# A change to a kernel

A Trainium2 kernel in raw Bass. Each change is traced through the code before it is run; then its result is given, and at the end why.

## The kernel

This version passes the check below. Parts that the changes do not touch are left out, as marked.

~~~python
import concourse.bass as bass
from concourse import mybir
from contextlib import ExitStack
P = 128
N, E, D = 6250, 100000, 128
NT = -(-N // P)
NTP = NT + 1
NPAD = NTP * P
EC = -(-E // P)
EPAD = EC * P
H, C, K5, T4 = 4, 32, 5, 4
S = 4
B = 4
U = 2 * B
# ... lines 15 to 22 left out
CLS = 10
HALF = 17
A0, A1 = D + H * K5, D + H
HID = 256
def gnn(nc, x, src, dst, windows, edge_windows, W0, W0T, attI, attJ, probs, importance, bias0,
        Ws, WsT, Wd, WdT, attS, attD, bias1, w1a, b1a, w1b, b1b, w1c, b1c, w2a, b2a, w2b, b2b,
        w3T, out):
    fp32, bf16, i32, u32 = mybir.dt.float32, mybir.dt.bfloat16, mybir.dt.int32, mybir.dt.uint32
    ALU, ACT, AX = mybir.AluOpType, mybir.ActivationFunctionType, mybir.AxisListType
    ds = bass.ds
    V, A, PE, G = nc.vector, nc.scalar, nc.tensor, nc.gpsimd
# ... lines 34 to 39 left out
    tab0_d = dram("table_layer0", [NPAD, T4 * A0], fp32)
# ... lines 41 to 46 left out
    with top:
        def sb(name, shape, dt=fp32, ctx=top):
            return ctx.enter_context(nc.sbuf_tensor(name, shape, dt))
# ... lines 50 to 52 left out
        def sem(name):
            live.append(nc.alloc_semaphore(name=name))
            return live[-1]
# ... lines 56 to 66 left out
        xr = sb("xr", [P, NTP, D])
        ident = sb("ident", [P, P])
        identb = sb("identb", [P, P], bf16)
        nid = sb("nid", [P, NTP], i32)
# ... lines 71 to 80 left out
        with ExitStack() as ph:
            e32 = [sb(f"e32_{w}", [P, EC], i32, ph) for w in "ds"]
            part = [[sb(f"part_{w}{q}", [P, EC], i32, ph) for q in "lh"] for w in "ds"]
            lo = [sb(f"lo_{w}", [P, EC], bf16, ph) for w in "ds"]
            hi = [sb(f"hi_{w}", [P, EC], bf16, ph) for w in "ds"]
# ... lines 86 to 144 left out
            def _(sp):
                for w, e in enumerate((dst, src)):
                    sp.dma_start(e32[w][:, :], e).then_inc(edges_in[w], 16)
                sp.wait_ge(consts, 1)
                for s in range(S):
                    for r in range(NPAD // P):
                        sp.dma_start(sum_d[s][r * P:(r + 1) * P, :], zeros[:, 0:D]).then_inc(zeroed, 16)
                sp.wait_ge(perm_out, 16 * NT)
                sp.dma_start(permrec[:, 0:NT, :],
                             perm_d[0:NT * P, :].rearrange("(j p) w -> p j w", p=P)).then_inc(perm_in, 16)
                sp.wait_ge(items_ok, 1)
                sp.dma_start(item_d.rearrange("(p c) w -> p c w", p=P), items[:, :, :]).then_inc(items_out, 16)
                sp.wait_ge(items_out, 16)
                sp.wait_ge(zeroed, 16 * S * (NPAD // P))
            @block.gpsimd
            def _(pool):
                G.memset(zeros[:, :], 0.0).then_inc(consts, 1)
                G.memset(cones[:, :], 1.0).then_inc(cst2, 1)
                G.memset(zerob[:, :], 0.0).then_inc(cst2, 1)
                G.memset(ones[:, :], 1.0).then_inc(cst2, 1)
                G.memset(ident[:, :], 0.0).then_inc(cst2, 1)
                G.memset(strict[:, :], 0.0).then_inc(cst2, 1)
                G.memset(lower[:, :], 1.0).then_inc(cst2, 1)
# ... lines 168 to 176 left out
                G.iota(nnum[:, :], [[P, NT]], base=0, channel_multiplier=1).then_inc(cst2, 1)
# ... lines 178 to 188 left out
                for j in range(NT):
                    G.indirect_dma_start(out=perm_d, out_offset=bass.IndirectOffsetOnAxis(ap=ranki[:, j:j + 1], axis=0),
                                         in_=noderec[:, j, :], in_offset=None).then_inc(perm_out, 16)
                pool.wait_ge(perm_ok, 1)
                G.partition_all_reduce(dmax[:, :], degI[:, :], P, bass.bass_isa.ReduceOp.max).then_inc(dmax_ok, 1)
            @block.vector
            def _(dve):
# ... lines 196 to 243 left out
                for q in range(CL // CLS):
                    dve.wait_ge(cls_cnt, q + 1)
                    for w, t in enumerate((behind, of_cls)):
                        last = V.tensor_copy(flat(t[:, q * CLS:(q + 1) * CLS, :]), cnt[q % 2][w][:, 0:CLS * NT])
                    last.then_inc(cls_use, 1)
# ... lines 249 to 296 left out
            def _(pe):
                for c in counted:
                    pe.sem_inc(c, 1)
                pe.wait_ge(cst2, 16)
                for w in range(2):
                    PE.matmul(hist[w][:, 0:NT], zerob[:, :], zerob[:, 0:NT], start=True, stop=False)
                    with pe.Fori(0, STEPS) as i:
                        for v in range(2):
                            pe.wait_ge(onehot[v], i + 1 + w * STEPS)
                            for t in range(HALF):
                                last = PE.matmul(hist[w][:, 0:NT], oneL[v][:, t, :], oneH[v][:, t, :],
                                                 start=False, stop=False)
                            last.then_inc(counted[v], 1)
                    last = PE.matmul(hist[w][:, 0:NT], zerob[:, :], zerob[:, 0:NT], start=False, stop=True)
                last.then_inc(hist_done, 1)
                pe.wait_ge(degs, 1)
                PE.matmul(pre[:, 0:NT], strict[:, :], degIn[:, :], start=True, stop=True)
                PE.matmul(pre[:, NT:2 * NT], ones[:, :], degIn[:, :], start=True, stop=True).then_inc(prefix, 1)
                pe.wait_ge(cls_ok, 1)
                for q in range(CL // CLS):
# ... lines 317 to 320 left out
                    PE.matmul(cnt[q % 2][1][:, 0:CLS * NT], onesb[:, :], c, start=True, stop=True).then_inc(cls_cnt, 1)
        def turns(eng):
            return eng.value_load(trips[0:1, 0:1], min_val=1, max_val=GMAX // U - 3)
        with ExitStack() as ph:
# ... lines 325 to 354 left out
            def serve(eng, b, gate):
                def fetch(i):
# ... lines 357 to 360 left out
                    eng.sem_inc(gate, 1)
# ... lines 362 to 378 left out
                eng.sem_inc(gate, 1)
            @block.sync
            def _(sp):
                serve(sp, 0, gate3)
            @block.scalar
            def _(act):
                serve(act, 1, gate2)
            @block.gpsimd
            def _(pool):
                n = turns(pool) + 1
                with pool.Fori(0, n) as i:
                    for b in range(2):
                        pool.wait_ge(win_ok[b], i + 1)
                        pool.sem_inc(gate, 1)
                        for u in range(B):
                            G.indirect_dma_start(out=we[b][:, u, :], out_offset=None, in_=windows,
                                                 in_offset=bass.IndirectOffsetOnAxis(ap=win[b][:, u:u + 1], axis=0)
                                                 ).then_inc(win_in[b], 16)
            @block.vector
            def _(dve):
# ... lines 399 to 404 left out
                for c in jk_used:
                    dve.sem_inc(c, 1)
# ... lines 407 to 445 left out
                with dve.Fori(0, n) as i:
# ... lines 447 to 452 left out
        rhs0i = sb("rhs0i", [P, T4, H * K5])
        rhs1 = sb("rhs1", [P, 3, D + 2 * H])
# ... lines 455 to 457 left out
        with ExitStack() as ph:
# ... lines 459 to 461 left out
            aI = sb("aI", [P, H * K5], fp32, ph)
            aJ = sb("aJ", [P, H * K5], fp32, ph)
            aS = sb("aS", [P, 3, H], fp32, ph)
            aD = sb("aD", [P, 3, H], fp32, ph)
            pk = sb("pk", [P, K5], fp32, ph)
            sm = sb("sm", [P, 2], fp32, ph)
# ... lines 468 to 474 stand in the diff
            block = ph.enter_context(nc.Block())
            @block.sync
            def _(sp):
                sp.dma_start(pk[:, :], probs.partition_broadcast(P)).then_inc(probs_in, 16)
                for to, frm in ((wT[:, :, :], W0T), (wsT[:, :, :], WsT), (wdT[:, :, :], WdT),
                                (aI[:, :], attI), (aJ[:, :], attJ), (aS[:, :, :], attS), (aD[:, :, :], attD),
                                (rhs0[:, :, 0:D], W0), (rhs1[:, :, 0:D], Ws),
                                (impt[:, :], importance.partition_broadcast(P)),
                                (bias[:, 0, :], bias0.partition_broadcast(P)),
# ... lines 484 to 496 stand in the diff
                for t in range(T4):
                    PE.matmul(wps[:, t * 40:t * 40 + 20], wT[:, t, :], aJ[:, :], start=True, stop=True)
                    PE.matmul(wps[:, t * 40 + 20:t * 40 + 40], wT[:, t, :], aI[:, :], start=True, stop=True)
                for l in range(3):
                    PE.matmul(wps[:, 160 + 8 * l:164 + 8 * l], wsT[:, l, :], aS[:, l, :], start=True, stop=True)
                    last = PE.matmul(wps[:, 164 + 8 * l:168 + 8 * l], wdT[:, l, :], aD[:, l, :], start=True, stop=True)
                last.then_inc(wp, 1)
            @block.scalar
            def _(act):
                act.wait_ge(mx, 1)
                A.activation(soft[:, :], pk[:, :], ACT.Exp).then_inc(ex, 1)
            @block.vector
            def _(dve):
# ... lines 510 to 517 left out
                dve.drain()
                V.tensor_scalar(soft[:, :], soft[:, :], sm[:, 1:2], None, ALU.mult)
                dve.wait_ge(wp, 1)
                v = wps[:, 0:160].rearrange("p (t w) -> p t w", t=T4)
# ... lines 522 to 528 stand in the diff
                tps = [pb(f"tps_{tag}{v}", [P, 512], fp32, ph) for v in range(2)]
                banks = max(p[0] for p in pieces) + 1
                mps = [[pb(f"mps_{tag}{v}{b}", [P, 512], fp32, ph) for b in range(banks)] for v in range(2)]
                fetched = sem(f"tile_copied_{tag}")
                turned = sem(f"tile_transposed_{tag}")
                stored = sem(f"transpose_stored_{tag}")
# ... lines 535 to 554 stand in the diff
                        pe.sem_inc(c, 1)
                    with pe.Fori(0, NTP // 2) as i:
                        for v in range(2):
                            pe.wait_ge(fetched, i * 2 + v + 1)
                            pe.wait_ge(stored, i * 2 + 1)
                            PE.transpose(tps[v][:, 0:P], hc[v][:, :], ident[:, :]).then_inc(turned, 1)
                        for v in range(2):
                            pe.wait_ge(stored, i * 2 + v + 2)
                            pe.wait_ge(staged, i * 2 + 1)
                            for b, a, z, op, _ in pieces:
                                last = PE.matmul(mps[v][b][:, a:z], ht[v][:, :], op, start=True, stop=True)
                            last.then_inc(mult, 1)
                @block.vector
                def _(dve):
                    for c in (staged,):
                        dve.sem_inc(c, 1)
                    with dve.Fori(0, NTP // 2) as i:
                        for v in range(2):
                            dve.wait_ge(mult, i * 2 + v + 2)
                            for b, a, z, _, to in pieces:
                                for lo_, hi_, dest in to:
                                    last = V.tensor_copy(dest(i * 2 + v), mps[v][b][:, lo_:hi_])
# ... lines 577 to 582 stand in the diff
                            ap=nid[:, j:j + 1].bitcast(u32), axis=0), in_=stage[:, j, :], in_offset=None
                        ).then_inc(rows_out, 16)
                    pool.wait_ge(rows_out, 16 * NTP)
        def attention(tag, T, table, own, acc, g, prod, zt):
            L = T * H
            ZW = H * K5 if T > 1 else H
            OW = T * ZW
            with ExitStack() as ph:
                rec = [sb(f"rec_{tag}{b}", [P, B, REC], i32, ph) for b in range(2)]
                if T > 1:
                    idx = [sb(f"idx_{tag}{b}", [P, B, S], i32, ph) for b in range(2)]
                    mask = [sb(f"mask_{tag}{b}", [P, B * S, T], fp32, ph) for b in range(2)]
                    al = sb(f"al_{tag}", [P, B * S, H], fp32, ph)
# ... lines 596 to 600 left out
                item_max = sb(f"item_max_{tag}", [P, L, B + 1], fp32, ph)
                run_max = sb(f"run_max_{tag}", [P, L, B + 1], fp32, ph)
                shrink_arg = sb(f"shrink_arg_{tag}", [P, 2, L, B + 1], fp32, ph)
# ... lines 604 to 609 stand in the diff
                own_in = [sem(f"own_in_{tag}{b}") for b in range(2)]
                rec_read = [sem(f"rec_read_by_vector_{tag}{b}") for b in range(2)]
                gathered = [sem(f"gathered_{tag}{b}") for b in range(2)]
# ... lines 613 to 618 left out
                summed = sem(f"products_summed_{tag}")
# ... lines 620 to 623 left out
                NREC = 3 if T > 1 else 1
                ahead = T > 1
                block = ph.enter_context(nc.Block())
                @block.sync
                def _(sp):
                    def fetch(i, b):
                        g0 = i * U + b * B
                        sp.wait_ge(rec_read[b], i + 1)
                        sp.dma_start(rec[b][:, :, :], rec_d[ds(g0, B), :, :].rearrange("u p w -> p u w")
                                     ).then_inc(rec_in[b], 16)
                        if T > 1:
                            sp.dma_start(idx[b][:, :, :], rec0_d[ds(g0, B), :, 0:S].rearrange("u p w -> p u w")
                                         ).then_inc(rec_in[b], 16)
                            sp.dma_start(mask[b][:, :, :].rearrange("p (u s) t -> p u (s t)", u=B),
                                         rec0_d[ds(g0, B), :, S:S + S * T].rearrange("u p w -> p u w").bitcast(fp32)
                                         ).then_inc(rec_in[b], 16)
                        sp.wait_ge(rec_in[b], (i + 1) * 16 * NREC)
                        sp.sem_inc(gate_s, 1)
# ... lines 642 to 652 left out
                def _(pool):
                    def gather(i, b):
                        pool.wait_ge(rec_in[b], (i + 1) * 16 * NREC)
                        for u in range(B):
                            pool.wait_ge(prods, (i * 2 + b) * B + u + 1)
                            pool.sem_inc(gate_p, 1)
                            for s in range(S):
                                at = (idx[b][:, u, s:s + 1] if T > 1 else
                                      rec[b][:, u, R_SRC + s:R_SRC + s + 1]).bitcast(u32)
                                G.indirect_dma_start(out=g[b][:, u, s, :], out_offset=None, in_=table,
                                                     in_offset=bass.IndirectOffsetOnAxis(ap=at, axis=0)
# ... lines 664 to 671 left out
                def _(act):
                    def exps(k, b):
                        act.wait_ge(scored, k + 1)
                        A.activation(sc[b][:, :, :, :], sc[b][:, :, :, :], ACT.Exp).then_inc(weighed, 1)
                        act.wait_ge(shr_arg, k + 1)
                        A.activation(shrink[b][:, :, :, :], shrink_arg[:, :, :, :], ACT.Exp).then_inc(shr_ok, 1)
                    def keep(j, z, total):
                        to = acc[:, ds(j, 1), :].rearrange("p a (l c) -> p (a l) c", c=C + 1)
                        A.activation(to[:, :, C], z, ACT.Copy)
                        A.activation(to[:, :, 0:C], total[:, 0:T * D].rearrange("p (l c) -> p l c", c=C),
                                     ACT.Copy).then_inc(kept, 1)
                    act.sem_inc(kept, 2 * B)
                    act.sem_inc(tiles_read, 2)
                    act.sem_inc(shr_ok, 1)
# ... lines 686 to 688 left out
                    with act.Fori(0, n) as i:
                        for b in range(2):
# ... lines 691 to 696 left out
                            A.drain().then_inc(tiles_read, 1)
                            act.wait_ge(z_ok, k + 1)
                            for u in range(B):
                                act.wait_ge(carried, k * B + u + 1)
# ... lines 701 to 712 stand in the diff
                            for u in range(B):
# ... lines 714 to 720 stand in the diff
                                          start=False, stop=True).then_inc(summed, 1)
                @block.vector
                def _(dve):
                    def scores(i, b):
# ... lines 725 to 728 left out
                        if T > 1:
                            for u in range(B):
                                V.tensor_tensor(zt[:, u, :, :].rearrange("p s (t w) -> p s t w", t=T),
                                                bc(ob[b][:, u, :].rearrange("p (t w) -> p t w", t=T), 1, S),
                                                bc(mask[b][:, u * S:(u + 1) * S, :], 3, ZW), ALU.add)
                            dve.drain()
                            V.tensor_reduce(z[:, :, :, :].rearrange("p u s w -> p (u s) w"),
                                            zt[:, :, :, :].rearrange("p u s (t w) -> p (u s) w t", t=T), AX.X, ALU.max)
                            dve.drain()
                        dve.wait_ge(gathered[b], (i + 1) * 16 * S * B)
                        if T > 1:
# ... lines 740 to 746 left out
                        if T > 1:
# ... lines 748 to 752 left out
                            V.tensor_tensor(sc[b][:, :, :, :].rearrange("p u s (t h) -> p (u s) t h", t=T),
                                            bc(al[:, :, :], 2, T), bc(mask[b][:, :, :], 3, H), ALU.add)
                        else:
                            V.tensor_tensor(sc[b][:, :, :, :], z[:, :, :, :],
                                            bc(rec[b][:, :, R_ANY:R_ANY + S].bitcast(fp32), 3, H), ALU.add)
# ... lines 758 to 768 left out
                    def maxima(k, b):
# ... lines 770 to 774 left out
                        V.tensor_tensor(shrink_arg[:, 1, :, 1:B + 1], item_max[:, :, 1:B + 1], run_max[:, :, 1:B + 1],
                                        ALU.subtract)
                        V.tensor_tensor(shrink_arg[:, 0, :, 1:B + 1], run_max[:, :, 0:B], lift[:, :, 1:B + 1], ALU.add)
                        dve.drain()
# ... lines 779 to 799 stand in the diff
                                        bc(shrink[b][:, 0, :, u + 1], 2, C), ALU.mult).then_inc(carried, 1)
                    def weights(k, b):
                        dve.wait_ge(weighed, k + 1)
                        dve.wait_ge(shr_ok, k + 2)
# ... lines 804 to 815 left out
                    for c in rec_read:
                        dve.sem_inc(c, 1)
                    dve.sem_inc(prods, 2 * B)
# ... lines 819 to 824 left out
                    V.memset(sums[1][B - 1][:, :], 0.0)
# ... lines 826 to 829 left out
                    with dve.Fori(0, n) as i:
                        for b in range(2):
                            k = i * 2 + b
                            if not ahead:
                                scores(i, b)
                                maxima(k, b)
                            weights(k, b)
# ... lines 837 to 850 stand in the diff
            root = sem(f"root_{tag}")
            def vector(dve):
                V.tensor_reduce(mean, v, AX.X, ALU.add)
                dve.drain()
# ... lines 855 to 868 left out
            def scalar(act):
                act.wait_ge(half, 1)
                A.activation(var, var, ACT.Sqrt).then_inc(root, 1)
            return vector, scalar
        with ExitStack() as att:
            SUMS0 = NTP * T4 * H * (C + 1)
            ROOM0 = NTP * T4 * A0
            big = sb("big", [P, max(ROOM0, SUMS0 + U * S * A0)], fp32, att)
            own1 = sb("own_layer1", [P, NTP, H], fp32, att)
# ... lines 878 to 880 left out
            stage0 = big[:, 0:ROOM0].rearrange("p (j w) -> p j w", j=NTP)
# ... lines 882 to 889 left out
            def scratch(T):
                hf = flat(h[:, :, :])
                n = S * T * D
                prod = [hf[:, v * n:(v + 1) * n].rearrange("p (s w) -> p s w", s=S) for v in range(2)]
                zt = hf[:, 2 * n:2 * n + B * S * T4 * H * K5].rearrange(
                    "p (u s w) -> p u s w", u=B, s=S) if T > 1 else None
                return prod, zt
            def at0(a, z):
                return lambda t: flat(stage0[:, ds(t, 1), a:z])
            r0 = flat(rhs0[:, :, :])
            own0 = flat(h[:, :, :])[:, 0:NTP * T4 * H * K5].rearrange("p (j w) -> p j w", j=NTP)
            node_table("L0", xr, rhs0,
                       [(0, 0, W2, r0[:, 0:W2], [(0, W2, at0(0, W2))]),
# ... lines 903 to 909 stand in the diff
                def _(sp):
                    sp.dma_start(own0_d, own0).then_inc(own_out, 16)
                    sp.wait_ge(own_out, 16)
                @block.vector
                def _(dve):
                    V.tensor_tensor(xr[:, :, :], xr[:, :, :], bc(bias[:, 0, :], 1, NTP), ALU.add)
                    dve.drain()
                    V.tensor_tensor(xr[:, :, :], xr[:, :, :], stage0[:, :, 0:D], ALU.add)
            L0 = T4 * H
# ... lines 919 to 923 left out
            attention("L0", T4, tab0_d.rearrange("n (t w) -> (n t) w", t=T4), own0_d, acc0, g0, *scratch(T4))
            ln_v, ln_s = normalised(xr[:, :, :], h[:, :, :], mean[:, :], var[:, :], "L0")
            with nc.Block() as block:
                @block.vector
                def _(dve):
# ... lines 929 to 934 left out
                    for t in range(T4):
                        V.tensor_scalar(srun[:, :, t * H:(t + 1) * H], srun[:, :, t * H:(t + 1) * H],
# ... lines 937 to 948 left out
                def _(act):
                    ln_s(act)
# ... lines 951 to 989 left out
                        def _(act):
                            ln_s(act)
                fresh_semaphores()
        with ExitStack() as mlp:
# ... lines 994 to 1005 left out
            with nc.Block() as block:
                @block.sync
                def _(sp):
                    for to, frm in ((w1[:, :, :], w1a), (w2[:, :, :], w1b), (w3[:, :, :], w1c), (w4[:, :, :], w2a),
                                    (w5[:, :, :], w2b), (ba[:, :], b1a), (bb[:, :], b1b),
                                    (bcr[:, :], b1c.partition_broadcast(P)), (b4[:, :], b2a.partition_broadcast(P)),
                                    (b5[:, :], b2b.partition_broadcast(P))):
                        sp.dma_start(to, frm).then_inc(wm_in, 16)
                    sp.wait_ge(wm_in, 160)
# ... lines 1015 to 1018 left out
            with ExitStack() as ph:
# ... lines 1020 to 1039 left out
                turned = sem("edges_transposed_m")
# ... lines 1041 to 1047 left out
                summed = sem("hidden2_summed_m")
# ... lines 1049 to 1052 left out
                def _(sp):
                    def fetch(i, u):
                        sp.wait_ge(rec_free[u], i + 1)
                        sp.dma_start(rec[u][:, :], rec_d[ds(i * U + u, 1), :, :]
                                     .rearrange("a p w -> (a p) w")).then_inc(rec_in[u], 16)
                    n = turns(sp)
                    with sp.Fori(0, n) as i:
                        for u in range(U):
                            fetch(i, u)
                    fetch(n, 0)
                @block.gpsimd
                def _(pool):
                    def gather(i, u):
                        pool.wait_ge(rec_in[u], (i + 1) * 16)
                        pool.wait_ge(turned_x, (i * U + u) * 2 + 2)
                        pool.sem_inc(gate, 1)
# ... lines 1069 to 1072 left out
                        for s in range(S):
                            G.indirect_dma_start(out=gx[u][:, s, :], out_offset=None, in_=tab2_d,
                                                 in_offset=bass.IndirectOffsetOnAxis(
# ... lines 1076 to 1083 left out
                def _(pe):
                    def turn_over(i, u):
# ... lines 1086 to 1088 left out
                        for s in range(S):
                            last = PE.transpose(psE[u % 2][:, s * P:(s + 1) * P], ge[u][:, s, :], ident[:, :])
                        last.then_inc(turned, 1)
                        pe.wait_ge(both1, g * 2 + 2)
                        for f in range(2):
                            for s in range(S):
                                last = PE.transpose(psX[f][:, s * P:(s + 1) * P], gx[u][:, s, f * P:(f + 1) * P],
                                                    ident[:, :])
                            last.then_inc(turned_x, 1)
                    def layer1(i, u):
                        g = i * U + u
                        pe.wait_ge(eT_ok, g + 1 + 2)
                        for f in range(2):
                            pe.wait_ge(both1, g * 2 + f + 1)
                            last = PE.matmul(ps1[f][:, :], w1[:, 1, f * P:(f + 1) * P], eT[u % 2][:, :],
                                             start=True, stop=True)
                            last.then_inc(lin1, 1)
                    def layer2(i, u):
# ... lines 1107 to 1115 left out
                        for f in range(2):
                            for k in range(2):
                                last = PE.matmul(ps2[f][:, :], w2[:, k, f * P:(f + 1) * P], h1[u % 2][k][:, :],
                                                 start=False, stop=(k == 1), skip_group_check=True)
                            last.then_inc(lin2, 1)
                    pe.sem_inc(lin2, 4)
                    pe.sem_inc(turned_x, 2 * U)
# ... lines 1123 to 1131 left out
                def _(act):
                    def store(i, u):
                        g = i * U + u
                        act.wait_ge(turned, g + 1)
                        A.activation(eT[u % 2][:, :], psE[u % 2][:, :], ACT.Copy).then_inc(eT_ok, 1)
                    def relu1(i, u):
                        g = i * U + u
                        act.wait_ge(lin2, g * 2 + 2)
                        for f in range(2):
                            act.wait_ge(both1, g * 2 + f + 3)
                            A.activation(h1[u % 2][f][:, :], h0[f][:, :], ACT.Relu, bias=ba[:, f:f + 1]).then_inc(act1, 1)
                    def relu2(i, u):
                        g = i * U + u
                        for f in range(2):
                            act.wait_ge(summed, g * 2 + f + 1)
# ... lines 1147 to 1149 left out
                    act.sem_inc(eT_ok, 2)
                    act.sem_inc(act2, 2)
                    act.sem_inc(act1, 2)
# ... lines 1153 to 1161 left out
                def _(dve):
# ... lines 1163 to 1176 left out
                    for c in rec_free:
                        dve.sem_inc(c, 1)
                    dve.sem_inc(summed, 2)
                    dve.sem_inc(both1, 2)
# ... lines 1181 to 1186 left out
                    with dve.Fori(0, n) as i:
                        for u in range(U):
# ... lines 1189 to 1192 left out
                            dve.sem_inc(gate_v, 1)
                            j = dve.value_load(rec[u][0:1, R_J:R_J + 1], min_val=0, max_val=NT)
                            for f in range(2):
                                dve.wait_ge(act2, g * 2 + f + 3)
                                V.tensor_reduce(part[f][:, :], h2[f][:, :, :].rearrange("p s n -> p n s"), AX.X, ALU.add
                                                ).then_inc(summed, 1)
                            dve.drain()
                            for f in range(2):
                                t = total[:, ds(j, 1), f, :].rearrange("p a n -> p (a n)")
                                last = V.tensor_tensor(t, t, part[f][:, :], ALU.add)
                            dve.wait_ge(gathered[u], (i + 1) * 16 * (S + 1))
                            dve.sem_inc(gate_v, 1)
                            V.drain().then_inc(rec_free[u], 1)
            with ExitStack() as ph:
# ... lines 1207 to 1220 left out
                fetched = sem("sums_fetched_n")
# ... lines 1222 to 1233 left out
                def _(act):
                    with act.Fori(0, NTP // 2) as i:
                        for v in range(2):
# ... lines 1237 to 1240 left out
                            A.activation(xc[v][:, :], flat(xr[:, ds(t, 1), :]), ACT.Copy).then_inc(fetched, 1)
                        for v in range(2):
                            act.wait_ge(tr1, i * 2 + v + 1)
                            A.activation(kT[v][:, :, :], pT[v][:, 0:3 * P].rearrange("p (a n) -> p a n", a=3),
                                         ACT.Copy).then_inc(st1, 1)
                        for v in range(2):
                            act.wait_ge(tr2, i * 2 + v + 1)
                            A.activation(zT[v][:, :, :], pT[v][:, 0:2 * P].rearrange("p (a n) -> p a n", a=2),
                                         ACT.Copy).then_inc(st2, 1)
                @block.tensor
                def _(pe):
                    for c in (fin,):
                        pe.sem_inc(c, 1)
                    with pe.Fori(0, NTP // 2) as i:
                        for v in range(2):
                            pe.wait_ge(fetched, i * 2 + v + 1)
                            for k in range(2):
                                last = PE.matmul(pA[v][:, 0:HID], su[v][:, k, :], w3[:, k, :], start=(k == 0), stop=(k == 1))
                            last.then_inc(aggp, 1)
                        for v in range(2):
                            pe.wait_ge(agg, i * 2 + v + 1)
                            PE.transpose(pT[v][:, 0:P], xc[v][:, :], ident[:, :])
                            for k in range(2):
                                last = PE.transpose(pT[v][:, (k + 1) * P:(k + 2) * P], ag[v][:, k * P:(k + 1) * P],
                                                    ident[:, :])
                            last.then_inc(tr1, 1)
                        for v in range(2):
                            pe.wait_ge(st1, i * 2 + v + 1)
                            for k in range(3):
                                last = PE.matmul(pZ[v][:, 0:HID], kT[v][:, k, :], w4[:, k, :], start=(k == 0), stop=(k == 2))
                            last.then_inc(lin, 1)
                        for v in range(2):
                            pe.wait_ge(hid, i * 2 + v + 1)
                            for k in range(2):
                                last = PE.transpose(pT[v][:, k * P:(k + 1) * P], zz[v][:, k * P:(k + 1) * P], ident[:, :])
                            last.then_inc(tr2, 1)
                        for v in range(2):
                            pe.wait_ge(st2, i * 2 + v + 1)
                            pe.wait_ge(added, i * 2 + 1)
                            for k in range(2):
                                last = PE.matmul(pO[v][:, 0:D], zT[v][:, k, :], w5[:, k, :], start=(k == 0), stop=(k == 1))
                            last.then_inc(fin, 1)
                @block.vector
                def _(dve):
                    for c in (added,):
                        dve.sem_inc(c, 1)
# ... lines 1287 to 1315 left out
                def _(dve):
                    V.tensor_tensor(xr[:, :, :], xr[:, :, :], bc(b5[:, :], 1, NTP), ALU.add)
                    dve.drain()
                    ln_v(dve)
                @block.scalar
                def _(act):
                    ln_s(act)
        fresh_semaphores()
        with ExitStack() as ph:
# ... lines 1325 to 1357 left out
            with nc.Block() as block:
                @block.sync
                def _(sp):
                    sp.dma_start(w3[:, :], w3T).then_inc(w_in, 16)
                    sp.wait_ge(w_in, 16)
                @block.gpsimd
                def _(pool):
                    for j in range(NTP):
                        G.indirect_dma_start(out=x3_d, out_offset=bass.IndirectOffsetOnAxis(
                            ap=nid[:, j:j + 1].bitcast(u32), axis=0), in_=xr[:, j, :], in_offset=None).then_inc(x_out, 16)
                    pool.wait_ge(blank_ok, 1)
                    for s in range(S):
                        pool.dma_start(sum_d[s][NPAD:ROWS, :], blank[:, :]).then_inc(added[s], 16)
                    pool.wait_ge(x_out, 16 * NTP)
                    for s in range(S):
                        pool.wait_ge(added[s], 16)
                @block.vector
                def _(dve):
                    V.memset(blank[:, :], 0.0).then_inc(blank_ok, 1)
                    V.tensor_scalar(iso[:, :], degO[:, :], 1.0, None, ALU.max).then_inc(deg_ok, 1)
                    V.tensor_scalar(spare[:, :], place[:, :], float(NT * P), None, ALU.add)
                    dve.wait_ge(root, 1)
                    V.reciprocal(iso[:, :], iso[:, :])
                    dve.drain()
                    V.tensor_tensor(h[:, :, :], xr[:, :, :], bc(iso[:, :], 2, D), ALU.mult)
                @block.scalar
                def _(act):
                    act.wait_ge(deg_ok, 1)
                    A.activation(iso[:, :], iso[:, :], ACT.Sqrt).then_inc(root, 1)
            with nc.Block() as block:
                @block.sync
                def _(sp):
                    n = turns(sp)
                    with sp.Fori(0, n) as i:
                        for u in range(U):
                            sp.wait_ge(used, i * U + u + 1)
                            sp.dma_start(rec[u][:, :], rec_d[ds(i * U + u, 1), :, :]
                                         .rearrange("a p w -> (a p) w")).then_inc(rec_in[u], 16)
                @block.tensor
                def _(pe):
                    pe.sem_inc(msg_ps, 2)
                    n = turns(pe)
                    with pe.Fori(0, n) as i:
                        for u in range(U):
                            g, v = i * U + u, u % 2
                            if v == 0:
                                for w in range(2):
                                    pe.wait_ge(spr_ok, g + w + 1)
                                    for s in range(S):
                                        last = PE.transpose(psR[w][:, s * P:(s + 1) * P], spread[w][:, s, :], ident[:, :])
                                    last.then_inc(rows_ok, 1)
# ... lines 1409 to 1411 left out
                            for s in range(S):
                                last = PE.matmul(psM[v][:, s * P:(s + 1) * P], same[v][:, s, :], scaled[v][:, :],
                                                 start=True, stop=True)
                            last.then_inc(msg_ps, 1)
                @block.scalar
                def _(act):
                    act.sem_inc(msg_ok, 2)
                    n = turns(act)
                    with act.Fori(0, n) as i:
                        for u in range(U):
                            g, v = i * U + u, u % 2
                            act.wait_ge(msg_ps, g + 3)
                            act.wait_ge(passed, g * S + 2 * S)
                            A.activation(flat(msg[u][:, :, :]), psM[v][:, :], ACT.Copy).then_inc(msg_ok, 1)
                @block.vector
                def _(dve):
                    dve.sem_inc(used, U)
                    n = turns(dve)
                    with dve.Fori(0, n) as i:
                        for u in range(U):
                            g, v = i * U + u, u % 2
                            if v == 0:
                                for w in range(2):
                                    dve.wait_ge(rec_in[u + w], (i + 1) * 16)
                                    dve.sem_inc(gate_v, 1)
# ... lines 1437 to 1440 left out
                                    V.tensor_copy(scaled[w][:, :], flat(h[:, ds(j, 1), :])).then_inc(sc_ok, 1)
# ... lines 1442 to 1475 left out
            with ExitStack() as fi:
# ... lines 1477 to 1479 left out
                hc = [sb(f"hcf{v}", [P, P], fp32, fi) for v in range(2)]
                ht = [sb(f"htf{v}", [P, P], fp32, fi) for v in range(2)]
# ... lines 1482 to 1490 left out
                fetched = sem("fetched_f")
                turned = sem("turned_f")
                stored = sem("stored_f")
# ... lines 1494 to 1501 left out
                    def _(sp):
                        def rows(t):
                            return t[0:NT * P, :].rearrange("(j p) c -> p j c", p=P)
                        sp.dma_start(xn[:, :, :], rows(x3_d)).then_inc(xn_in, 16)
                        sp.dma_start(q[0][:, :, :], rows(sum_d[0])).then_inc(q_in, 16)
                        for s in range(1, S):
                            if s > 1:
                                sp.wait_ge(q_used, s - 1)
                            sp.dma_start(q[1][:, :, :], rows(sum_d[s])).then_inc(q_in, 16)
                        sp.wait_ge(xn_in, 16)
                    @block.scalar
                    def _(act):
                        A.activation(ison[:, :], degOn[:, :], ACT.Sqrt).then_inc(mroot, 1)
                    @block.vector
                    def _(dve):
                        for s in range(1, S):
                            dve.wait_ge(q_in, 16 * (s + 1))
                            V.tensor_tensor(agg[:, :, :], agg[:, :, :], q[1][:, :, :], ALU.add).then_inc(q_used, 1)
                            dve.drain()
                        dve.wait_ge(mroot, 1)
                        V.reciprocal(ison[:, :], ison[:, :])
                        dve.drain()
                        V.tensor_tensor(agg[:, :, :], agg[:, :, :], bc(ison[:, :], 2, D), ALU.mult)
# ... lines 1525 to 1530 left out
                    def _(act):
                        act.sem_inc(stored, 1)
                        def body(i, vs):
                            for v in vs:
                                act.wait_ge(turned, i * 2 + 1)
                                A.activation(hc[v][:, :], flat(agg[:, ds(i * 2 + v, 1), :]), ACT.Copy).then_inc(fetched, 1)
                            for v in vs:
                                act.wait_ge(turned, i * 2 + v + 2)
                                act.wait_ge(mult, i * 2 + 1)
                                A.activation(ht[v][:, :], pt[v][:, 0:P], ACT.Copy).then_inc(stored, 1)
                        per_tile(act, body)
                    @block.tensor
                    def _(pe):
                        pe.sem_inc(turned, 1)
                        pe.sem_inc(mult, 1)
                        def body(i, vs):
                            for v in vs:
                                pe.wait_ge(fetched, i * 2 + v + 1)
                                pe.wait_ge(stored, i * 2 + 1)
                                PE.transpose(pt[v][:, 0:P], hc[v][:, :], ident[:, :]).then_inc(turned, 1)
                            for v in vs:
                                pe.wait_ge(stored, i * 2 + v + 2)
                                pe.wait_ge(relud, i * 2 + 1)
                                PE.matmul(pm[v][:, 0:D], ht[v][:, :], w3[:, :], start=True, stop=True).then_inc(mult, 1)
                        per_tile(pe, body)
                    @block.vector
                    def _(dve):
                        dve.sem_inc(relud, 1)
                        def body(i, vs):
                            for v in vs:
                                dve.wait_ge(mult, i * 2 + v + 2)
                                x_ = flat(xn[:, ds(i * 2 + v, 1), :])
                                V.scalar_tensor_tensor(x_, pm[v][:, 0:D], 0.0, x_, ALU.max, ALU.add).then_inc(relud, 1)
                        per_tile(dve, body)
# ... lines 1565 to 1567 left out
                    def _(dve):
                        ln_v(dve)
                        V.drain().then_inc(out_ok, 1)
                    @block.scalar
                    def _(act):
                        ln_s(act)
                    @block.sync
                    def _(sp):
                        sp.wait_ge(out_ok, 1)
                        full = N // P
                        sp.dma_start(out[0:full * P, :].rearrange("(j p) c -> p j c", p=P),
                                     xn[:, 0:full, :]).then_inc(out_out, 16)
                        sp.dma_start(out[full * P:N, :], xn[0:N - full * P, full, :]).then_inc(out_out, 16)
                        sp.wait_ge(out_out, 32)
# ... lines 1582 to 1632 left out
    arrays, _ = lay_out(inputs)
# ... lines 1634 to 1639 left out
~~~

## The check

Each version is built for the chip and then run in the instruction-level simulator with its race detector on. The run must end, and the outputs must be finite and agree with the reference within bounds. A version can fail by a data race, a semaphore race, a deadlock, NaN or inf, wrong values, a read of memory that it has not written, or a refusal by the build. The simulator fills memory that was never written with NaN and refuses most reads of bytes that still belong to an earlier tile.

## Change 1, to the kernel above

~~~diff
--- before.py
+++ after.py
@@ -468,7 +468,6 @@
             wps = pb("wps", [P, 512], fp32, ph)
             w_in = sem("weights_in")
             probs_in = sem("probs_in")
-            x_in = sem("x_in")
             wp = sem("score_weights_done")
             mx = sem("probs_max_ready")
             ex = sem("probs_exp_ready")
@@ -484,13 +483,6 @@
                                 (bias[:, 1:4, :], bias1.partition_broadcast(P))):
                     sp.dma_start(to, frm).then_inc(w_in, 16)
                 sp.wait_ge(w_in, 16 * 12)
-            @block.gpsimd
-            def _(pool):
-                for j in range(NTP):
-                    G.indirect_dma_start(out=xr[:, j, :], out_offset=None, in_=x,
-                                         in_offset=bass.IndirectOffsetOnAxis(ap=nid[:, j:j + 1].bitcast(u32), axis=0)
-                                         ).then_inc(x_in, 16)
-                pool.wait_ge(x_in, 16 * NTP)
             @block.tensor
             def _(pe):
                 pe.wait_ge(w_in, 16 * 12)
@@ -522,7 +514,7 @@
                 V.tensor_copy(rhs0[:, :, D:A0], v[:, :, 0:20])
                 V.tensor_copy(rhs0i[:, :, :], v[:, :, 20:40])
                 V.tensor_copy(rhs1[:, :, D:D + 2 * H], wps[:, 160:184].rearrange("p (l w) -> p l w", l=3))
-        def node_table(tag, frm, rhs, pieces, stage, table):
+        def node_table(tag, frm, rhs, pieces, stage, table, source=None):
             with ExitStack() as ph:
                 ht = [sb(f"ht_{tag}{v}", [P, P], fp32, ph) for v in range(2)]
                 hc = [sb(f"hc_{tag}{v}", [P, P], fp32, ph) for v in range(2)]
@@ -535,20 +527,26 @@
                 mult = sem(f"tile_multiplied_{tag}")
                 staged = sem(f"tile_staged_{tag}")
                 rows_out = sem(f"rows_out_{tag}")
+                groups = 5 if source is not None else 1
+                TG = NTP // groups
+                rows_in = [sem(f"rows_in_{tag}{q}") for q in range(groups)]
                 block = ph.enter_context(nc.Block())
                 @block.scalar
                 def _(act):
                     for c in (stored,):
                         act.sem_inc(c, 1)
-                    with act.Fori(0, NTP // 2) as i:
-                        for v in range(2):
-                            act.wait_ge(turned, (i * 2 + v - 1 if v else i * 2) + 1)
-                            A.activation(hc[v][:, :], frm[:, ds(i * 2 + v, 1), :].rearrange("p a c -> p (a c)"),
-                                         ACT.Copy).then_inc(fetched, 1)
-                        for v in range(2):
-                            act.wait_ge(turned, i * 2 + v + 2)
-                            act.wait_ge(mult, i * 2 + 1)
-                            A.activation(ht[v][:, :], tps[v][:, 0:P], ACT.Copy).then_inc(stored, 1)
+                    for q in range(groups):
+                        if source is not None:
+                            act.wait_ge(rows_in[q], TG * 16)
+                        with act.Fori(q * TG // 2, (q + 1) * TG // 2) as i:
+                            for v in range(2):
+                                act.wait_ge(turned, (i * 2 + v - 1 if v else i * 2) + 1)
+                                A.activation(hc[v][:, :], frm[:, ds(i * 2 + v, 1), :].rearrange("p a c -> p (a c)"),
+                                             ACT.Copy).then_inc(fetched, 1)
+                            for v in range(2):
+                                act.wait_ge(turned, i * 2 + v + 2)
+                                act.wait_ge(mult, i * 2 + 1)
+                                A.activation(ht[v][:, :], tps[v][:, 0:P], ACT.Copy).then_inc(stored, 1)
                 @block.tensor
                 def _(pe):
                     for c in (turned, mult):
@@ -577,6 +575,11 @@
                             last.then_inc(staged, 1)
                 @block.gpsimd
                 def _(pool):
+                    if source is not None:
+                        for j in range(NTP):
+                            G.indirect_dma_start(out=frm[:, j, :], out_offset=None, in_=source,
+                                                 in_offset=bass.IndirectOffsetOnAxis(
+                                                     ap=nid[:, j:j + 1].bitcast(u32), axis=0)).then_inc(rows_in[j // TG], 16)
                     for j in range(NTP):
                         pool.wait_ge(staged, j + 2)
                         G.indirect_dma_start(out=table, out_offset=bass.IndirectOffsetOnAxis(
@@ -604,6 +607,8 @@
                 shrink = [sb(f"shrink_{tag}{b}", [P, 2, L, B + 1], fp32, ph) for b in range(2)]
                 item_z = sb(f"item_z_{tag}", [P, L, B + 1], fp32, ph)
                 run_z = [sb(f"run_z_{tag}{b}", [P, L, B + 1], fp32, ph) for b in range(2)]
+                PROD = (0, 1, 2, 1)
+                prod = [*prod, sb(f"prod_{tag}", [P, S, T * D], fp32, ph)]
                 carry = [sb(f"carry_{tag}{u}", [P, T * D], fp32, ph) for u in range(2)]
                 sums = [[pb(f"sums_{tag}{b}{u}", [P, 512], fp32, ph) for u in range(B)] for b in range(2)]
                 rec_in = [sem(f"rec_in_{tag}{b}") for b in range(2)]
@@ -701,12 +706,12 @@
                                 act.wait_ge(kept, k * B + u + 2 * B)
                                 keep(js[u], run_z[b][:, :, u], sums[b][u - 1] if u else sums[1 - b][B - 1])
                     j = act.value_load(tile[1][0:1, B:B + 1], min_val=0, max_val=NT)
-                    act.wait_ge(summed, n * U + 2)
+                    act.wait_ge(summed, n * U + 4)
                     act.wait_ge(kept, n * U + 2 * B)
                     keep(j, run_z[1][:, :, B], sums[1][B - 1])
                 @block.tensor
                 def _(pe):
-                    pe.sem_inc(summed, 2)
+                    pe.sem_inc(summed, 4)
                     n = turns(pe)
                     with pe.Fori(0, n) as i:
                         for b in range(2):
@@ -714,7 +719,7 @@
                                 pe.wait_ge(prods, (i * 2 + b) * B + u + 1 + 2 * B)
                                 pe.wait_ge(kept, (i * 2 + b) * B + u + 2)
                                 for s in range(S):
-                                    PE.matmul(sums[b][u][:, 0:T * D], ident[:, :], prod[u % 2][:, s, :],
+                                    PE.matmul(sums[b][u][:, 0:T * D], ident[:, :], prod[PROD[u]][:, s, :],
                                               start=(s == 0), stop=False)
                                 pe.wait_ge(carried, (i * 2 + b) * B + u + 1)
                                 PE.matmul(sums[b][u][:, 0:T * D], ident[:, :], carry[u % 2][:, :],
@@ -779,21 +784,21 @@
                         V.tensor_tensor(shrink_arg[:, 0, :, 1:B + 1], shrink_arg[:, 0, :, 1:B + 1],
                                         run_max[:, :, 1:B + 1], ALU.subtract).then_inc(shr_arg, 1)
                     def weigh(k, b, u):
-                        dve.wait_ge(summed, k * B + u + 1)
+                        dve.wait_ge(summed, k * B + u + 1 + (2 if u % 2 else 0))
                         w = sc[b][:, u, :, :]
                         if T > 1:
                             for s in range(S):
                                 last = V.tensor_tensor(
-                                    prod[u % 2][:, s, :].rearrange("p (t h c) -> p t h c", t=T, h=H),
+                                    prod[PROD[u]][:, s, :].rearrange("p (t h c) -> p t h c", t=T, h=H),
                                     bc(w[:, s, :].rearrange("p (t h) -> p t h", t=T), 3, C),
                                     bc(g[b][:, u, s, 0:D].rearrange("p (h c) -> p h c", h=H), 1, T), ALU.mult)
                         else:
-                            last = V.tensor_tensor(prod[u % 2][:, :, :].rearrange("p s (h c) -> p s h c", h=H),
+                            last = V.tensor_tensor(prod[PROD[u]][:, :, :].rearrange("p s (h c) -> p s h c", h=H),
                                                    bc(w, 3, C),
                                                    g[b][:, u, :, 0:D].rearrange("p s (h c) -> p s h c", h=H), ALU.mult)
                         last.then_inc(prods, 1)
                     def carry_on(k, b, u):
-                        dve.wait_ge(summed, k * B + u + 2)
+                        dve.wait_ge(summed, k * B + u + 4)
                         before = sums[b][u - 1] if u else sums[1 - b][B - 1]
                         V.tensor_tensor(carry[u % 2][:, :].rearrange("p (l c) -> p l c", c=C),
                                         before[:, 0:T * D].rearrange("p (l c) -> p l c", c=C),
@@ -837,14 +842,14 @@
                             weigh(k, b, 0)
                             carry_on(k, b, 0)
                             weigh(k, b, 1)
+                            weigh(k, b, 2)
+                            carry_on(k, b, 1)
                             if ahead:
                                 scores(i + b, 1 - b)
-                            carry_on(k, b, 1)
-                            weigh(k, b, 2)
+                            carry_on(k, b, 2)
+                            weigh(k, b, 3)
                             if ahead:
                                 maxima(k + 1, 1 - b)
-                            carry_on(k, b, 2)
-                            weigh(k, b, 3)
                             carry_on(k, b, 3)
         def normalised(v, t, mean, var, tag):
             half = sem(f"variance_{tag}")
@@ -903,7 +908,7 @@
                         (1, 0, W2, r0[:, W2:2 * W2], [(0, W2, at0(W2, 2 * W2))]),
                         (2, 0, T4 * 20, flat(rhs0i[:, :, :]),
                          [(0, T4 * 20, lambda t: flat(own0[:, ds(t, 1), :]))])],
-                       stage0, tab0_d)
+                       stage0, tab0_d, source=x)
             own_out = sem("own_parts_stored")
             with nc.Block() as block:
                 @block.sync
~~~

### Trace

1. The hunks in order.
 - Weights block: semaphore `x_in` and the gpsimd gather of `x` into `xr` go.
 - `node_table` gains `source`, `groups`, `TG` and the semaphores `rows_in`. The scalar loop splits into `groups` loops, and Pool gathers `frm` before it scatters.
 - `attention` gains `PROD = (0, 1, 2, 1)` and a third product buffer of `[P, S, T * D]` fp32.
 - `summed` is preloaded with 4 instead of 2. The last scalar wait, the `weigh` wait and the `carry_on` wait change with it. PE and `weigh` index `prod[PROD[u]]`.
 - The vector order becomes weigh 0, carry 0, weigh 1, weigh 2, carry 1, scores, carry 2, weigh 3, maxima, carry 3.
 - The L0 call passes `source=x`.

2. Removed gather. Its only printed wait was `pool.wait_ge(x_in, 16 * NTP)`, removed with it. Does anything read `xr` between the weights block and `node_table("L0", xr, ...)`? The printed weights code reads `wT`, `aI`, `aJ`, `pk` and `wps`, among others, never `xr`. `nid` was read by the old gather in the earlier block, so it is ready for the later one. `xr` itself is allocated outside the phases.

3. Group arithmetic. NT = ceil(6250/128) = 49 and NTP = 50, so TG = 10. The scalar loops run i over 0–4, 5–9, 10–14, 15–19 and 20–24, which is 25 trips in all, equal to PE's and vector's `NTP // 2`. The bounds are `q * TG // 2` = 0, 5, 10, 15, 20 with no rounding, and i stays absolute. Its waits on `turned` and `mult` therefore carry the same values as one loop did: at i = 5, v = 0 the wait is `turned >= 11`, one preload plus ten transposes. With `source=None`, groups is 1, TG is 50 and the bounds are 0 to 25.

4. Who orders the gathered bytes? Gathers j = 10q to 10q+9 each add 16 to `rows_in[q]`, total 160, and scalar waits `TG * 16` = 160 before tiles 10q to 10q+9. The Trainium skill's DMA page warns that intermediate counts over several DMAs in flight say nothing about one DMA. Here the wait is for the full sum of all ten, so none can be missing. Group 4 covers tiles 40–49, so tile 49 is included. Each group has its own semaphore, so another group's increments cannot fill the count.

5. Can Pool and the rest lock? Pool issues all 50 gathers with no wait, then waits `staged` at j + 2. Of Pool's work scalar needs only the gathers; PE needs `fetched`, and vector needs `mult`; none needs a scatter. The loop closes. Pool does not wait on `rows_in` itself, but scalar waits on all five groups before leaving the block, and the following block's vector writes of `xr` come after that block. The scatter reads `stage0`, in `big`, and `own0` lies in `h`; neither overlaps `xr`.

6. Third product buffer. Is it visible under the same name? `prod = [*prod, sb(...)]` rebinds the parameter before the engine closures are defined; `prod[0]` and `prod[1]` remain the views of `h`. For T4, n = 4·4·128 = 2048 floats: the views cover 0–4095 and `zt` covers 4096–5375 of 6400, and the new buffer is separate. PE reads `[:, s, :]`, 512 fp32 columns, one bank of output, as before. For u = 2, vector writes all S slices of index 2 before `prods` reaches PE's wait value.

7. The `summed` counts. Let item number g = k·B + u. PE preloads 4, so item g complete means at least g + 5.
 - Even u: the wait `g + 1` means item g − 4 is complete. Buffer 0 is used only by u = 0 and buffer 2 only by u = 2, so the last user is g − 4. Exact.
 - Odd u: the wait `g + 3` means item g − 2 is complete. Buffer 1 alternates between u = 1 and u = 3, so the last user is g − 2. Exact.
 - Carry: the wait `g + 4` means item g − 1 is complete, whose bank `before` reads; `carry[u % 2]` was last read by g − 2.
 First trip: weigh 0 waits 1, carry 0 waits 4, weigh 1 waits 4, weigh 2 waits 3; all are met by the preload. Carry 1 waits 5, item 0. Carry 2 and weigh 3 both wait 6, item 1. Carry 3 waits 7, item 2. In a middle trip, k = 5: weigh 1 has g = 21, waits 24, item 19, which is the previous u = 3. Last: scalar waits `n * U + 4`, exactly every item.

8. Does the new order deadlock? PE's item 0 needs weigh 0, then carry 0, both ahead of carry 1 on vector. Item 1 needs weigh 1 and carry 1, both ahead of carry 2 and weigh 3. Item 2 needs weigh 2 and carry 2, both ahead of carry 3. Item 3 needs weigh 3 and carry 3, and the next carry 0 waits for it. `prods` rises in order 0, 1, 2, 3, matching PE. PE's `kept` wait is g + 2 with 8 preloaded, so it needs the keep numbered g − 7, which reads bank g − 8: an earlier pass over the same eight banks.

9. Do the moved `scores` and `maxima` starve? `scores` for k + 1 waits on gathers; a gather of item g' needs `prods` for g' − 8, from k − 1, already done. It writes `sc[1 - b]`, last read by weigh of k − 1. `zt` is disjoint from every product. `maxima` now precedes carry 3 instead of carry 2; the exponential it feeds writes `shrink[1 - b]`, while carry 3 reads `shrink[b]`. Lines 691–696, where scalar calls the exponentials, are left out, so their exact position is not shown. The printed keep loop itself waits only on `carried` and `kept`.

10. Bank and queue neighbours. Carry 1 and carry 2 may now be consecutive in the T = 1 path: they write `carry[1]` and `carry[0]` and read different banks. Neither reads the other's output, so the Trainium skill's VectorE warning about same-engine read-after-write has no producer here. Vector reads bank g − 1 only after `summed`, and scalar copies that bank only after `act.wait_ge(carried, k * B + u + 1)`. PE's next groups use other banks, so no PSUM collision arises from the shift.

11. SBUF growth is 4·512·4 = 8192 bytes per partition in L0. Printed large holders: `big` is max(29600, 26400 + 4736)·4 = 124544; `xr` is 25600; `h`, from its views, is 25600. Together that is 175744, leaving about 37,000 of the about 208 KiB that the Trainium skill's SBUF page gives. Other known pieces, such as `rhs0` 2368, `rhs1` 1632, bias 2048, carries 4096 and the new 8192, bring it to 194080. The smaller score and maximum buffers add roughly 11 KB. Several persistent allocations are in left-out lines, so the total cannot be formed; it is tight but the visible part fits.

12. Weighing. No count, buffer or order fails. The riskiest new access is the early write of `prod[2]` by weigh 2, closed by `dve.wait_ge(summed, k * B + u + 1 + (2 if u % 2 else 0))` against the preload of 4; the moved gather closes on `act.wait_ge(rows_in[q], TG * 16)`. The residual doubt is SBUF space. The forecast is a pass.

Verdict before the run: it passes the check (chance of passing: 83 in 100).

### Result

The version passed the check.

## Why change 1 passed

A near version failed with a semaphore race:

~~~text
SemaphoreRace: Activation (I-11122) waits for semaphore $111 rows_in_L0 >= 16, which can be met by Pool (I-1788) (incremented it to 16) and also by Pool (I-1830) (incremented it to 240): on hardware the wait may pass after either.
~~~

From that version to this one:

~~~diff
--- before.py
+++ after.py
@@ -528,5 +528,7 @@
                 staged = sem(f"tile_staged_{tag}")
                 rows_out = sem(f"rows_out_{tag}")
-                rows_in = sem(f"rows_in_{tag}")
+                groups = 5 if source is not None else 1
+                TG = NTP // groups
+                rows_in = [sem(f"rows_in_{tag}{q}") for q in range(groups)]
                 block = ph.enter_context(nc.Block())
                 @block.scalar
@@ -534,15 +536,16 @@
                     for c in (stored,):
                         act.sem_inc(c, 1)
-                    with act.Fori(0, NTP // 2) as i:
-                        for v in range(2):
-                            act.wait_ge(turned, (i * 2 + v - 1 if v else i * 2) + 1)
-                            if source is not None:
-                                act.wait_ge(rows_in, (i * 2 + v + 1) * 16)
-                            A.activation(hc[v][:, :], frm[:, ds(i * 2 + v, 1), :].rearrange("p a c -> p (a c)"),
-                                         ACT.Copy).then_inc(fetched, 1)
-                        for v in range(2):
-                            act.wait_ge(turned, i * 2 + v + 2)
-                            act.wait_ge(mult, i * 2 + 1)
-                            A.activation(ht[v][:, :], tps[v][:, 0:P], ACT.Copy).then_inc(stored, 1)
+                    for q in range(groups):
+                        if source is not None:
+                            act.wait_ge(rows_in[q], TG * 16)
+                        with act.Fori(q * TG // 2, (q + 1) * TG // 2) as i:
+                            for v in range(2):
+                                act.wait_ge(turned, (i * 2 + v - 1 if v else i * 2) + 1)
+                                A.activation(hc[v][:, :], frm[:, ds(i * 2 + v, 1), :].rearrange("p a c -> p (a c)"),
+                                             ACT.Copy).then_inc(fetched, 1)
+                            for v in range(2):
+                                act.wait_ge(turned, i * 2 + v + 2)
+                                act.wait_ge(mult, i * 2 + 1)
+                                A.activation(ht[v][:, :], tps[v][:, 0:P], ACT.Copy).then_inc(stored, 1)
                 @block.tensor
                 def _(pe):
@@ -577,5 +580,5 @@
                             G.indirect_dma_start(out=frm[:, j, :], out_offset=None, in_=source,
                                                  in_offset=bass.IndirectOffsetOnAxis(
-                                                     ap=nid[:, j:j + 1].bitcast(u32), axis=0)).then_inc(rows_in, 16)
+                                                     ap=nid[:, j:j + 1].bitcast(u32), axis=0)).then_inc(rows_in[j // TG], 16)
                     for j in range(NTP):
                         pool.wait_ge(staged, j + 2)
~~~

The place most easily broken is the moved gather. Pool issues 50 indirect DMAs with no wait between them, and scalar reads the tiles of `frm` in order.

The near version put all 50 on one `rows_in` and waited `(i * 2 + v + 1) * 16`. Its message says that `rows_in_L0 >= 16` can be met by the increment to 16 and also by the one to 240, that is 15 × 16. The sum does not say which gather landed.

The deciding rule comes from the message and from the Trainium skill's DMA page: DMAs need not complete in the order of their issue, up to 16 engines finish independently, and a wait part-way through a semaphore shared by DMAs in flight can be filled by a later one.

This version has `rows_in[j // TG]` and `act.wait_ge(rows_in[q], TG * 16)`. Each semaphore receives 10 × 16 = 160 and scalar waits for 160, so the wait needs all ten gathers and passes only when tiles 10q to 10q+9 have landed. `act.Fori(q * TG // 2, (q + 1) * TG // 2)` then reads exactly those ten.

The product reorder holds because `weigh` waits `summed` for item g − 4 (even u) or g − 2 (odd u) against the preload of 4.

The trace in hindsight. Step 4 decided it: "Here the wait is for the full sum of all ten", recounted as 10 × 16 = 160 on each of five semaphores, which is the difference from the near version. Steps 7 and 8 also recount correctly: item g complete gives `summed` g + 5.



Step 9 rested on left-out lines for where scalar runs the exponentials. Step 11 rested on an inferred size of `h`, a guess of "roughly 11 KB" and unseen persistent buffers. The pass settles that the kernel builds with the 8192 added bytes and ends in the simulator; a run on a chip is not run.

To carry over. When a gather is moved so that its consumer starts before every DMA has landed, check that each wait equals the full total of the increments its semaphore can receive by then, apart from increments ordered after the ones it counts, for example with a separate semaphore per group waited on.
